# A change to a kernel

A Trainium2 kernel in raw Bass. Each change is traced through the code before it is run; then its result is given, and at the end why.

## The inputs

From the reference program:

~~~python
kernel_name = 'mk_perceiver_d2_seqx_r2_9aad09'
~~~

The reference program's inputs, by name, type and shape:

~~~text
x: float32 [16, 64, 512]
ctx_512: float32 [16, 1601, 256]
L0_xattn_Wq: float32 [512, 512]
L0_xattn_bq: float32 [512]
L0_xattn_Wk: float32 [256, 512]
L0_xattn_bk: float32 [512]
L0_xattn_Wv: float32 [256, 512]
L0_xattn_bv: float32 [512]
L0_xattn_Wo: float32 [512, 512]
L0_xattn_bo: float32 [512]
L0_attn_W_logA: float32 [16, 1, 32]
L0_attn_b_logA: float32 [16, 1]
L0_attn_W_XBC: float32 [16, 160, 32]
L0_attn_b_XBC: float32 [16, 160]
L0_attn_W_gate: float32 [16, 32, 32]
L0_attn_b_gate: float32 [16, 32]
L0_attn_W_out: float32 [512, 512]
L0_attn_b_out: float32 [512]
L0_ffn_router_w: float32 [16, 512]
L0_ffn_router_b: float32 [16]
L0_ffn_w1: float32 [2048, 512]
L0_ffn_b1: float32 [2048]
L0_ffn_w2: float32 [512, 2048]
L0_ffn_b2: float32 [512]
L1_xattn_Wq: float32 [512, 512]
L1_xattn_bq: float32 [512]
L1_xattn_Wk: float32 [256, 512]
L1_xattn_bk: float32 [512]
L1_xattn_Wv: float32 [256, 512]
L1_xattn_bv: float32 [512]
L1_attn_Wq: float32 [512, 64]
L1_attn_Wk: float32 [512, 64]
L1_attn_Wv: float32 [512, 512]
L1_ffn_w_gate: float32 [1536, 512]
L1_ffn_w_up: float32 [1536, 512]
L1_ffn_w_down: float32 [512, 1536]
~~~

## The kernel

This version passes the check below. Parts that the changes do not touch are left out, as marked.

~~~python
from contextlib import ExitStack
import numpy as np
import concourse.bass as bass
from concourse import mybir
F32 = mybir.dt.float32
BF16 = mybir.dt.bfloat16
I16 = mybir.dt.int16
U16 = mybir.dt.uint16
ALU = mybir.AluOpType
ACT = mybir.ActivationFunctionType
AX = mybir.AxisListType.X
P = 128
B, L, D = 16, 64, 512
TOK = B * L
NT = TOK // P
KD = D // P
NK, CD = 1601, 256
KC = CD // P
H, DH = 16, D // 16
NPAIR = H // 2
KTILES = [(n, min(P, NK - n)) for n in range(0, NK, P)]
CHUNKS = [(n, min(512, NK - n)) for n in range(0, NK, 512)]
NTG = 4
TGROUPS = [KTILES[4 * j:4 * j + 4] for j in range(NTG)]
QW = 401
QUARTERS = [(0, QW)] + [(QW + (QW - 1) * c, QW - 1) for c in range(3)]
# ... lines 27 to 39 left out
class Kit:
    def __init__(self, nc, d, out):
        self.nc, self.d, self.out = nc, d, out
        self.used = []
        self.stats = None
# ... lines 45 to 48 left out
        self.queries = nc.dram_tensor("q_rows", (B, P // 4, 4 * 2 * KD * L), BF16, kind="Internal").ap()
        self.scratch = {n: nc.dram_tensor(f"parts_{n}", (P, 2, WCOLS), BF16, kind="Internal").ap()
                        for n in Dequant.MATRICES}
    def sb(self, ctx, name, shape, dt=F32):
        return ctx.enter_context(self.nc.sbuf_tensor(name, shape, dt))
    def ps(self, ctx, name, shape, dt=F32):
        return ctx.enter_context(self.nc.psum_tensor(name, shape, dt))
    def sem(self, ctx, name):
        self.used.append(self.nc.alloc_semaphore(name=name))
# ... lines 58 to 68 stand in the diff
            pe.matmul(bank[:, 0:2 * P], pattern[:, 0:P], pattern, start=True, stop=True)
    def clear_semaphores(self):
        self.nc.clear_and_free_semaphores(self.used)
        self.used = []
        self.nc.all_engine_barrier()
class Norm:
    def __init__(self, k, ctx, name, x, ident, banks, xT, loaded=None, xhat=None, split=None, home=None):
# ... lines 76 to 78 left out
        if home is None:
            self.stats = k.sb(ctx, name + "_stats", [P, NT, 6]) if loaded else k.stats
# ... lines 81 to 83 left out
        else:
            self.stats = home[:, 0:6 * NT].rearrange("p (t n) -> p t n", t=NT)
# ... lines 86 to 99 left out
    def small_on_vector(self, dve):
        before = NT if self.loaded else 0
        if self.loaded:
            for t in range(NT):
                dve.wait_ge(*self.loaded(t))
                dve.bn_stats(self.stats[:, t, :], self.x[:, t, :]).then_inc(self.s_stats, 1)
            dve.wait_ge(self.s_stats, before)
        for t in range(NT):
            dve.bn_aggr(self.meanvar[:, t, :], self.stats[:, t, :]).then_inc(self.s_stats, 1)
        dve.wait_ge(self.s_stats, before + NT)
        ve, root, r, u = (self.small[:, n, :] for n in range(4))
        dve.tensor_scalar(ve, self.meanvar[:, :, 1], EPS, None, ALU.add).then_inc(self.s_var, 1)
# ... lines 112 to 118 left out
        dve.tensor_scalar(u, u, -0.5, 1.5, ALU.mult, ALU.add).then_inc(self.s_var, 1)
# ... lines 120 to 122 left out
    def hat_on_vector(self, dve, tiles):
        for t in tiles:
            dve.tensor_scalar(self.xhat[:, t, :], self.x[:, t, :], self.meanvar[:, t, 0:1],
                              self.rstd[:, t, :], ALU.subtract, ALU.mult).then_inc(self.s_hat, 1)
    def on_tensor(self, pe):
        for t in range(NT):
            self.turn_on_tensor(pe, t)
    def turn_on_tensor(self, pe, t, ready=None):
        pe.wait_ge(*(ready or (self.s_hat, t + 1)))
        if t >= len(self.banks):
            pe.wait_ge(self.s_xT, t - len(self.banks) + 1)
        for j in range(KD):
            last = pe.transpose(self.banks[t % len(self.banks)][:, j * P:(j + 1) * P],
                                self.xhat[:, t, j * P:(j + 1) * P], self.ident[:])
        last.then_inc(self.s_turned, 1)
    def on_scalar(self, nc, act):
        self.root_on_scalar(nc, act)
        for t in range(NT):
            self.turned_on_scalar(nc, act, t)
    def root_on_scalar(self, nc, act):
        act.wait_ge(self.s_var, 1)
        nc.scalar.activation(self.small[:, 1, :], self.small[:, 0, :], ACT.Sqrt).then_inc(self.s_root, 1)
    def turned_on_scalar(self, nc, act, t):
        act.wait_ge(self.s_turned, t + 1)
        for dst in (self.xT,) if self.split is None else (self.xT, self.split[0]):
# ... lines 148 to 155 stand in the diff
                              ALU.subtract).then_inc(self.s_low, 1)
class SharedNorm(Norm):
    HALF = NT // 2
# ... lines 159 to 166 left out
    def wait_turned(self, eng, tiles):
        eng.wait_ge(self.s_xT, sum(t < tiles for t in self.BY_SCALAR))
        eng.wait_ge(self.s_xT_dve, sum(t < tiles for t in self.BY_VECTOR))
    def turn_on_tensor(self, pe, t):
        if t < self.HALF:
            pe.wait_ge(self.s_hat, t + 1)
        else:
            pe.wait_ge(self.s_hat_act, t - self.HALF + 1)
        if t >= len(self.banks):
            self.wait_turned(pe, t - len(self.banks) + 1)
        for j in range(KD):
            last = pe.transpose(self.banks[t % len(self.banks)][:, j * P:(j + 1) * P],
                                self.xhat[:, t, j * P:(j + 1) * P], self.ident[:])
        last.then_inc(self.s_turned, 1)
    def on_scalar(self, nc, act):
        self.root_on_scalar(nc, act)
        act.wait_ge(self.s_shift, 1)
        for t in range(self.HALF, NT):
            nc.scalar.activation(self.xhat[:, t, :], self.x[:, t, :], ACT.Identity, bias=self.shift[:, t:t + 1],
                                 scale=self.rstd[:, t, :]).then_inc(self.s_hat_act, 1)
        for t in self.BY_SCALAR:
            act.wait_ge(self.s_turned, t + 1)
            nc.scalar.copy(self.xT[:, :, t * P:(t + 1) * P],
                           self.banks[t % len(self.banks)][:].rearrange("p (j n) -> p j n", j=KD)).then_inc(self.s_xT, 1)
# ... lines 191 to 246 left out
def cross0_batches(k, ident, tri, low, qT, wk, wv, bk, catT, bvT, wo):
    nc, d = k.nc, k.d
    with ExitStack() as ctx:
        stage = k.sb(ctx, "x0_stage", [P, 2, KC, QW])
        chi = k.sb(ctx, "x0_ctx_hi", [P, KC, NKP], BF16)
        clo = k.sb(ctx, "x0_ctx_lo", [P, KC, NKP], BF16)
        qp = k.sb(ctx, "x0_q_rows", [P, 2, 4, 2, KD, L], BF16)
# ... lines 254 to 264 left out
        sums_of = [a[:, 2 * NKT:2 * NKT + NPAIR * L].rearrange("p (a q) -> p a q", a=NPAIR) for a in homes]
        shares_of = [a[:, 2 * NKT + NPAIR * L:2 * NKT + NPAIR * L + 4 * L] for a in homes]
# ... lines 267 to 272 left out
        zero = k.sb(ctx, "x0_zero", [P, KC])
# ... lines 274 to 279 left out
        wkf = late_k[:, KD * TOK:KD * TOK + KC * KD * WKW].rearrange("p (j n) -> p j n", j=KC)
        wvf = late_p[:, 0:KC * D].rearrange("p (j n) -> p j n", j=KC)
        qf = late_p[:, KC * D:KC * D + 1024].rearrange("p (u n) -> p u n", u=2)
        bq = late_p[:, KC * D + 1024:KC * D + 1024 + KD]
        norm_home = late_p[:, KC * D + 1024 + KD:KC * D + 1024 + KD + 13 * NT]
# ... lines 285 to 289 left out
        s_x = [k.sem(ctx, f"q0_x_in{n}") for n in range(2)]
# ... lines 291 to 303 left out
        norm = Norm(k, ctx, "q0", x, ident, quarter[0:2], xT, lambda t: (s_x[t // 4], 16), xhat=x, home=norm_home)
# ... lines 305 to 333 left out
        ctxT = d["ctxT"].rearrange("b (j p) n -> p b j n", p=P)
# ... lines 335 to 342 left out
        def _(sp):
            def load_chunk(b, c, ready):
                if b >= B:
                    return
                if ready is not None:
                    sp.wait_ge(clo_done, ready)
                n0, n = QUARTERS[c]
                sp.dma_start(stage[:, c % 2, :, 0:n], ctxT[:, b, :, n0:n0 + n]).then_inc(ctx_in[c % 2], 16)
            def load_queries(b, free):
# ... lines 352 to 355 left out
                for r in range(4):
                    sp.dma_start(qp[32 * r:32 * r + 32, b % 2].rearrange("p a h m q -> p (a h m q)"),
                                 k.queries[b]).then_inc(qp_in[b % 2], 16)
            xv = d["x"].rearrange("(t p) n -> p t n", p=P)
            for n in range(2):
                sp.dma_start(x[:, 4 * n:4 * n + 4, :], xv[:, 4 * n:4 * n + 4, :]).then_inc(s_x[n], 16)
# ... lines 362 to 372 left out
            for a in range(4):
                sp.dma_start(k.queries[:, :, 512 * a:512 * a + 512].rearrange("b p n -> p b n"),
# ... lines 375 to 426 left out
        def _(pool):
# ... lines 428 to 437 left out
            def high_part(b, c, ready):
                n = QUARTERS[c][1]
                pool.wait_ge(ctx_in[c % 2], 16 * (2 * b + (c // 2 + 1)))
                pool.wait_ge(ring_full, ready)
                pool.tensor_tensor(chi[:, :, QW * c:QW * c + n], stage[:, c % 2, :, 0:n],
                                   zero[:].unsqueeze(2).broadcast_to([P, KC, n]), ALU.add).then_inc(chi_done, 1)
# ... lines 444 to 466 left out
            pool.affine_select(out=tri[:, L:P], in_=tri[:, L:P], compare_op=ALU.is_ge, fill=0.0, base=-L,
                               pattern=[[0, P - L]], channel_multiplier=1).then_inc(s_const, 1)
# ... lines 469 to 471 left out
            pool.affine_select(out=low[:, 0:L], in_=low[:, 0:L], compare_op=ALU.is_ge, fill=FAR, base=L - 1,
                               pattern=[[0, L]], channel_multiplier=-1).then_inc(s_const, 1)
# ... lines 474 to 496 left out
        def _(pe):
# ... lines 498 to 500 left out
            def project(n, b_next, g):
# ... lines 502 to 507 left out
                for i, (hl_w, src, j) in enumerate(steps):
                    if kind == "K":
                        w0 = WKW * m + ROWS * (-turned(c) % NROW)
                        n0, w = QW * c, QUARTERS[c][1]
# ... lines 512 to 517 left out
            def scores_of(b, p):
                par = b % 2
                if p == 0:
                    pe.wait_ge(qp_in[par], 64 * (b // 2 + 1))
# ... lines 522 to 622 left out
        def _(act):
            def project_hi(n, par, g):
                kind, c, m = PROJ[n]
                act.wait_ge(ring_full, g + 1)
                if kind == "K":
                    n0, w = QW * c, QUARTERS[c][1]
# ... lines 629 to 652 left out
            for b, plan in enumerate(PLANS):
                for p in range(len(plan)):
# ... lines 655 to 657 left out
                    for e, g, vector in ring_events(b, p):
# ... lines 659 to 668 left out
                        if e[0] == "out":
                            act.wait_ge(hi_done, g)
                            act.wait_ge(ring_full, g + 1)
                            nc.scalar.copy(shares_of[e[1] == B - 1], ring[g % RING][:, 4 * L:8 * L]).then_inc(hi_done, 1)
# ... lines 673 to 680 left out
        def _(dve):
# ... lines 682 to 685 left out
            def project_hi(n, par, g):
                kind, c, m = PROJ[n]
                dve.wait_ge(ring_full, g + 1)
                if kind == "K":
                    n0, w = QW * c, QUARTERS[c][1]
                    dve.tensor_scalar(kT[:, par, 0, m, n0:n0 + w], ring[g % RING][:, 0:w],
                                      bk[:, KD * turned(c) + m:KD * turned(c) + m + 1], None, ALU.add).then_inc(hi_done, 1)
# ... lines 693 to 696 left out
            def project_lo(n, par, g):
                kind, c, m = PROJ[n]
                dve.wait_ge(hi_done, g + 1)
                if kind == "K":
                    n0, w = QW * c, QUARTERS[c][1]
                    dve.scalar_tensor_tensor(
                        kT[:, par, 1, m, n0:n0 + w], ring[g % RING][:, 0:w],
                        bk[:, KD * turned(c) + m:KD * turned(c) + m + 1],
                        kT[:, par, 0, m, n0:n0 + w], ALU.add, ALU.subtract).then_inc(ring_free, 1)
                else:
                    kw = PTILES[m][1]
                    dve.tensor_tensor(v[0:kw, par, m, :, 1, :],
                                      ring[g % RING][0:kw, :].rearrange("p (h d) -> p h d", h=H),
                                      v[0:kw, par, m, :, 0, :], ALU.subtract).then_inc(ring_free, 1)
# ... lines 711 to 713 left out
            def residual(t):
# ... lines 715 to 717 left out
                dve.tensor_tensor(home_x[:, t, :], home_x[:, t, :], kept[t] if t < NT - 1 else bo,
                                  ALU.add).then_inc(x_done, 1)
# ... lines 720 to 723 left out
            def summed(g):
                dve.wait_ge(pv_done, g + 1)
                dve.tensor_reduce(sums_of[g >= LAST][:, g % NPAIR, :], pv[:, 0:2 * L].rearrange("p (s q) -> p q s", s=2), AX,
                                  ALU.add).then_inc(sum_done, 1)
# ... lines 728 to 737 left out
            dve.tensor_tensor(fold[:], half[:, :, 0, :], half[:, :, 1, :], ALU.add).then_inc(fold_set, 1)
# ... lines 739 to 746 left out
            for n, (m, c) in enumerate(qgroups):
                dve.wait_ge(s_q, n + 1)
                dve.tensor_scalar(qf[:, n % 2, :], quarter[2 + n % 2], bq[:, m:m + 1], float(DH) ** -0.5,
                                  ALU.add, ALU.mult).then_inc(s_qf, 1)
# ... lines 751 to 763 left out
            for b, plan in enumerate(PLANS):
                for p in range(len(plan)):
# ... lines 766 to 777 left out
                    for e, g, vector in ring_events(b, p):
# ... lines 779 to 787 left out
                        elif e[0] in ("tile", "bias"):
# ... lines 789 to 797 left out
                            for n, done in ((0, hi_done), (D // 2, ring_free)):
                                w = slice(n, n + D // 2)
                                dve.tensor_tensor(to[:, w], ring[g % RING][:, w], to_add[:, w], ALU.add).then_inc(done, 1)
# ... lines 801 to 811 left out
def state_space(k, ident, tri, x):
    nc, d = k.nc, k.d
    with ExitStack() as ctx:
# ... lines 815 to 829 left out
        cT = k.sb(ctx, "m_cT", [P, NPAIR, TOK])
# ... lines 831 to 860 left out
        s_x = k.sem(ctx, "m_x_full")
# ... lines 862 to 878 left out
        norm = Norm(k, ctx, "m", x, ident, banks[0:2], xT)
# ... lines 880 to 888 left out
        def _(pool):
# ... lines 890 to 893 left out
            for i in range(16):
# ... lines 895 to 898 left out
                pool.tensor_tensor(fw_parts[:, u, 0], fw[:, u], zero[:].broadcast_to([P, 1024]), ALU.add).then_inc(s_fhi, 1)
# ... lines 900 to 902 left out
        def _(sp):
# ... lines 904 to 918 left out
            def load_part(i):
                if i >= 2:
                    sp.wait_ge(s_flo, i - 1)
                if i < 8:
                    src = d["L0_ffn_w1"].rearrange("(j p) n -> p j n", p=P)[:, i // 2, 1024 * (i % 2):1024 * (i % 2) + 1024]
                    sp.dma_start(fw[:, i % 2], src).then_inc(s_fw[i % 2], 16)
                else:
                    src = d["L0_ffn_w2"].rearrange("(j p) n -> p j n", p=P)[:, 2 * (i - 8):2 * (i - 8) + 2, :]
                    sp.dma_start(fw[:, i % 2].rearrange("p (j n) -> p j n", j=2), src).then_inc(s_fw[i % 2], 16)
# ... lines 928 to 930 left out
            for i in range(16):
                for h, done in ((0, s_fhi), (1, s_flo)):
                    sp.wait_ge(done, i + 1)
                    src = fw_parts[:, i % 2, h].rearrange("p (q n) -> p q n", q=2)
# ... lines 935 to 938 left out
                    sp.dma_start(to, src).then_inc(s_fout[i % 2], 16)
# ... lines 940 to 944 left out
        def _(pe):
            def inputs(t):
# ... lines 947 to 953 left out
                last.then_inc(s_x, 1)
# ... lines 955 to 957 left out
            for t in range(NT):
                inputs(t)
                if t + 2 < NT:
                    norm.turn_on_tensor(pe, t + 2)
# ... lines 962 to 1005 left out
            for n, (t, g) in enumerate(units):
# ... lines 1007 to 1018 left out
                for a in range(4):
                    half = NS * ((a + t // 4) % 2)
                    r = slice(half, half + NS)
                    last = pe.matmul(banks[2 + 2 * (n % 2) + a % 2][:, P * (a // 2):P * (a // 2) + P],
                                     bT[r, 2 * g + a // 2, tile],
                                     cT[r, 2 * g + a // 2, tile], start=True, stop=True)
# ... lines 1025 to 1036 left out
        def _(act):
# ... lines 1038 to 1040 left out
            norm.root_on_scalar(nc, act)
            for t in range(NT):
                norm.turned_on_scalar(nc, act, t)
# ... lines 1044 to 1048 left out
            for n, (w, g, c) in enumerate(steps):
                act.wait_ge(s_p, n + 1)
                for i in range(2):
                    nc.scalar.activation((bT, cT)[w][:, 2 * g + i, 512 * c:512 * c + 512], banks[SETS[n % 3] + i],
# ... lines 1053 to 1060 left out
        def _(dve):
            norm.on_vector(dve)
            dve.wait_ge(s_w, 16 * 6)
            for t in range(NT):
                dve.wait_ge(s_x, t + 1)
                if t >= 2:
                    dve.wait_ge(s_xn, t - 1)
                dve.tensor_tensor(xb[:, t % 2, :].rearrange("p (b g n) -> p b g n", b=2, g=2), projected(t)[:, :, :, 0:P],
                                  bX[:].rearrange("p (b g n) -> p b g n", b=2, g=2), ALU.add).then_inc(s_xb, 1)
                dve.tensor_tensor(la[:, t, :].rearrange("p (b g n) -> p b g n", b=2, g=2), projected(t)[:, :, :, P:XA],
                                  bA[:].rearrange("p (b g n) -> p b g n", b=2, g=2), ALU.add).then_inc(s_la, 1)
# ... lines 1072 to 1076 left out
            dve.tensor_scalar(barred[:], tri[:].unsqueeze(1).broadcast_to([P, 4, P]), -BARRED, BARRED,
                              ALU.mult, ALU.add).then_inc(s_bar, 1)
# ... lines 1079 to 1093 left out
            for n in range(2 * KD):
                dve.wait_ge(s_g, n + 1)
                dve.tensor_scalar(gT[:, n // 2, 512 * (n % 2):512 * (n % 2) + 512], banks[4 + n % 2],
                                  bG[:, n // 2:n // 2 + 1], None, ALU.add).then_inc(s_gT, 1)
# ... lines 1098 to 1112 left out
            for n, (t, g) in enumerate(units):
# ... lines 1114 to 1116 left out
                if 4 <= n < 4 + NT:
                    dve.tensor_tensor(x[:, n - 4, :], x[:, n - 4, :], bO[:], ALU.add).then_inc(s_xo, 1)
            for n in range(len(units) - 3, len(units)):
                gated(n)
            for t in range(NT):
                dve.wait_ge(s_xo, NT)
                dve.wait_ge(s_o, t + 1)
                dve.tensor_tensor(x[:, t, :], x[:, t, :], banks[6 + t % 2][:], ALU.add).then_inc(s_out, 1)
# ... lines 1125 to 1130 left out
def block_ffn(k, ident, x, wqk, bqk):
    nc, d = k.nc, k.d
    with ExitStack() as ctx:
# ... lines 1134 to 1183 left out
        norm = Norm(k, ctx, "f", x, ident, banks[0:2], xT, xhat=xhat, split=(xs[:, 0], xs[:, 1]))
# ... lines 1185 to 1187 left out
        AHEAD = 4
# ... lines 1189 to 1222 left out
        def _(pe):
            def routed(t):
                pe.wait_ge(norm.s_xT, t + 1)
                for j in range(KD):
                    last = pe.matmul(banks[2 + 4 * (t // 4)][:, NB * (t % 4):NB * (t % 4) + NB], xT[:, j, t * P:(t + 1) * P], rw[:, j, :],
                                     start=(j == 0), stop=(j == KD - 1))
                if t % 4 == 3:
                    last.then_inc(s_r, 1)
# ... lines 1231 to 1239 stand in the diff
                if c == 0 and blk % 4 == 0:
                    pe.wait_ge(w1_in[blk // 4], 16)
                if blk == 0:
                    pe.wait_ge(norm.s_low, 4 * c + 4)
                if n in (4, 5):
                    pe.wait_ge(s_v[n - 4], 1)
                if n >= 6:
                    pe.wait_ge(s_masked, n - 5)
                for i, (hw, hx) in enumerate(TERMS):
                    for j in range(KD):
                        pe.matmul(hidden_banks[n % 6][:], w1[:, blk // 4, hw, j, blk % 4 * BW:blk % 4 * BW + BW],
                                  xs[:, hx, j, 512 * c:512 * c + 512], start=(i == 0 and j == 0), stop=False)
# ... lines 1252 to 1254 left out
                          start=False, stop=True).then_inc(s_h, 1)
            def turned_masks(c):
                pe.wait_ge(s_v[c], 12)
# ... lines 1258 to 1265 stand in the diff
            for n in range(AHEAD):
                masks(n)
            for n in range(AHEAD, len(groups)):
# ... lines 1269 to 1272 left out
                hidden(n)
# ... lines 1274 to 1283 left out
            def next_weights():
# ... lines 1285 to 1292 left out
                for m in range(KC):
# ... lines 1294 to 1296 left out
                for j in range(KD):
                    last = pe.matmul(out_banks[KD][:, KC:KC + 1], wkb[:, j, CD:CD + 1].broadcast_to([P, P]), bq[:, j:j + 1],
# ... lines 1299 to 1305 left out
        @block.scalar
        def _(act):
            def high(n):
# ... lines 1309 to 1316 stand in the diff
            for n, (blk, c) in enumerate(groups):
                act.wait_ge(s_h, n + 1)
                if n >= MASKED:
# ... lines 1320 to 1332 left out
                nc.scalar.copy(wqk[:, a, :], next_banks[a][:, 0:CD + 1]).then_inc(s_nextc, 1)
            act.wait_ge(s_next, KD + 1)
            nc.scalar.copy(bqk[:], out_banks[KD][:, 0:KC + 1]).then_inc(s_nextc, 1)
# ... lines 1336 to 1342 stand in the diff
            def tiles(c):
                return slice(4 * c, 4 * c + 4)
            def wide(a):
                return a.unsqueeze(2).broadcast_to([P, 4, NB])
            def softmax(c):
                dve.wait_ge(s_r, c + 1)
                z, p, s = logit[:, tiles(c), :], prob[:, tiles(c), :], stat[:, :, tiles(c)]
                dve.tensor_tensor(z, banks[2 + 4 * c][:, 0:4 * NB].rearrange("p (t n) -> p t n", t=4),
                                  rb[:].unsqueeze(1).broadcast_to([P, 4, NB]), ALU.add).then_inc(s_v[c], 1)
# ... lines 1352 to 1356 left out
                dve.tensor_reduce(s[:, 1], p, AX, ALU.add).then_inc(s_v[c], 1)
# ... lines 1358 to 1361 left out
            def compared(c):
                p = prob[:, tiles(c), :]
# ... lines 1364 to 1370 left out
            def beaten(c):
                dve.wait_ge(s_v[c], 8)
                dve.tensor_reduce(rank[:, 0, tiles(c), :], beats[:, 1], AX, ALU.add).then_inc(s_v[c], 1)
            def beating(c):
                dve.wait_ge(s_v[c], 8)
                dve.tensor_reduce(rank[:, 1, tiles(c), :], beats[:, 1].rearrange("p t i j -> p t j i"), AX,
                                  ALU.add).then_inc(s_v[c], 1)
            def masked_of(c):
                dve.wait_ge(s_v[c], 10)
                dve.tensor_tensor(rank[:, 2, tiles(c), :], rank[:, 0, tiles(c), :], rank[:, 1, tiles(c), :],
# ... lines 1381 to 1383 left out
                dve.scalar_tensor_tensor(mask[:, tiles(c), :], rank[:, 2, tiles(c), :], float(NB - 1 - TOPK),
                                         order[:].broadcast_to([P, 4, NB]), ALU.add, ALU.is_lt).then_inc(s_v[c], 1)
            def turned_mask(c):
                dve.wait_ge(s_mtt, c + 1)
                dve.tensor_scalar(maskT[:, 512 * c:512 * c + 512], banks[c][0:NB, :], -1.0, OFF,
# ... lines 1389 to 1397 stand in the diff
            compared(1)
            below(1)
            beaten(1)
            beating(1)
            masked_of(1)
            for n in range(len(groups)):
                if n == SECOND:
                    turned_mask(1)
                if n >= NB and n - NB < NT:
                    dve.tensor_tensor(x[:, n - NB, :], x[:, n - NB, :], b2[:], ALU.add).then_inc(s_xo, 1)
                for i in dq.fronts(n):
                    dq.front_on_vector(dve, i)
                for i in dq.turns(n):
                    dq.low_on_vector(dve, i)
            dve.wait_ge(s_xo, NT)
            for t in range(NT):
                for slot in range(len(groups) + 3 * t, len(groups) + 3 * t + 3):
                    for i in dq.fronts(slot):
                        dq.front_on_vector(dve, i)
                    for i in dq.turns(slot):
                        dq.low_on_vector(dve, i)
# ... lines 1419 to 1432 stand in the diff
def cross1_queries(k, ident, x, wqk, bqk, qk, cq, cT, cT_in, cn, cn_in):
    nc, d = k.nc, k.d
    with ExitStack() as ctx:
# ... lines 1436 to 1446 left out
        s_x = k.sem(ctx, "yq_x_done")
        norm = SharedNorm(k, ctx, "yq", x, ident, banks[0:2] + banks[4:8], xT)
        block = ctx.enter_context(nc.Block())
        kgroups = [(m, c) for c in range(2) for m in range(KC)]
        @block.sync
# ... lines 1452 to 1461 stand in the diff
        def _(pe):
            norm.on_tensor(pe)
            for n, (m, c) in enumerate(kgroups):
# ... lines 1465 to 1470 left out
                if n == KC:
# ... lines 1472 to 1481 left out
        def _(act):
            norm.on_scalar(nc, act)
        @block.vector
        def _(dve):
            def keyed_out(n):
                m, c = kgroups[n]
                dve.wait_ge(s_k, n + 1)
                dve.tensor_scalar(qk[:, 4 * c:4 * c + 4, m, :], keyed[n][:].rearrange("p (t q) -> p t q", q=P),
                                  bqk[:, m:m + 1], None, ALU.add).then_inc(s_qk, 1)
# ... lines 1491 to 1493 left out
            def value_bias(t):
                dve.tensor_tensor(x[:, t, :], x[:, t, :], bv[:], ALU.add).then_inc(s_x, 1)
# ... lines 1496 to 1506 left out
            keyed_out(3)
            dve.wait_ge(s_col, 1)
            dve.tensor_scalar(cq[:], banks[6][:, 0:NT], bqk[:, KC:KC + 1], None, ALU.add).then_inc(s_x, 1)
# ... lines 1510 to 1516 stand in the diff
        oT = k.sb(ctx, "y_oT", [P, KC * P])
        wv = k.sb(ctx, "y_wv", [P, KC, D])
        stat = k.sb(ctx, "y_stat", [P, 2, 4])
        rinv = k.sb(ctx, "y_rinv", [P, 1])
        score = k.ps(ctx, "y_score", [P, 2048])
        tb = [k.ps(ctx, f"y_turn{n}", [P, 512]) for n in range(2)]
# ... lines 1523 to 1529 stand in the diff
        s_t = k.sem(ctx, "y_turn_full")
        s_tf = k.sem(ctx, "y_turn_free")
        s_pv = k.sem(ctx, "y_pv_full")
        s_inv = k.sem(ctx, "y_inv_done")
        s_o = k.sem(ctx, "y_o_done")
        s_wo = k.sem(ctx, "y_wout_full")
        s_to = k.sem(ctx, "y_o_turned")
        s_of = k.sem(ctx, "y_oT_done")
# ... lines 1538 to 1593 stand in the diff
                    last.then_inc(s_t, 1)
                def product(j):
                    pe.wait_ge(s_tf, 4 * (u - 1) + j + 1)
                    for i, (k0, kw) in enumerate(TGROUPS[j]):
                        for s in range(2):
                            last = pe.matmul(pv[L * s:L * s + L, 0:CD], pT[0:kw, j, P * i + L * s:P * i + L * s + L],
                                             cn[0:kw, other, s, 4 * j + i, :],
                                             start=(j == 0 and i == 0), stop=(j == NTG - 1))
                    return last
                if finish:
                    pe.wait_ge(s_o, u - 1)
                    for j in range(KC):
# ... lines 1606 to 1626 stand in the diff
                    product(1)
                    turn(3)
                    product(2)
                    product(3).then_inc(s_pv, 1)
            each_tile(pe, tile)
        @block.scalar
        def _(act):
            def tile(u, par, scores, products, finish):
# ... lines 1635 to 1638 left out
                if finish:
                    act.wait_ge(s_to, u - 1)
                    nc.scalar.copy(oT[:], pv[:, CD:CD + KC * P]).then_inc(s_of, 1)
# ... lines 1642 to 1644 left out
                if scores:
                    act.wait_ge(s_m, 3 * u + 3)
                    nc.scalar.activation(prob[:, par, :], score[:, 0:NK], ACT.Exp, bias=stat[:, par, 2:3],
                                         accum_out=stat[:, par, 3:4]).then_inc(s_e, 1)
# ... lines 1649 to 1652 left out
        @block.vector
        def _(dve):
            def tile(u, par, scores, products, finish):
                if scores:
# ... lines 1657 to 1673 stand in the diff
                    dve.wait_ge(s_e, u)
                    dve.reciprocal(rinv[:], stat[:, other, 3:4]).then_inc(s_inv, 1)
                    dve.wait_ge(s_inv, u)
                    dve.wait_ge(s_pv, u)
# ... lines 1678 to 1680 left out
def self1(k, ident, low, x, wug, wd, w_in):
    nc, d = k.nc, k.d
    with ExitStack() as ctx:
# ... lines 1684 to 1698 left out
        s_s = k.sem(ctx, "s_scores_full")
# ... lines 1700 to 1707 left out
        s_x = k.sem(ctx, "s_x_done")
        norm = SharedNorm(k, ctx, "sn", x, ident, banks[0:6], xT)
# ... lines 1710 to 1721 left out
        def _(pe):
# ... lines 1723 to 1735 left out
            def scores(c):
# ... lines 1737 to 1741 left out
                last.then_inc(s_s, 1)
# ... lines 1743 to 1747 left out
            def outputs(t):
                pe.wait_ge(s_vc, t + 1)
                pe.wait_ge(s_tc, t // HALF + 1)
                if t >= 2:
                    pe.wait_ge(s_x, t - 1)
                pe.matmul(banks[2 + t % 2][:], pT[:, t, :], v[:, t, :], start=True, stop=True).then_inc(s_o, 1)
            k.keep_busy(pe, ident, banks[7], 15)
            for t in range(HALF + 2):
                norm.turn_on_tensor(pe, t)
            pe.wait_ge(s_in, 48)
            queries_keys(0)
            for t in range(HALF + 2, NT):
                norm.turn_on_tensor(pe, t)
# ... lines 1761 to 1782 left out
        def _(act):
# ... lines 1784 to 1791 left out
            norm.on_scalar(nc, act)
# ... lines 1793 to 1799 left out
        def _(dve):
# ... lines 1801 to 1805 left out
            for c in range(2):
                part = slice(HALF * c, HALF * c + HALF)
                dve.wait_ge(s_s, c + 1)
                dve.tensor_tensor(sc[:, part, :], banks[4 + c][:].rearrange("p (t n) -> p t n", t=HALF),
                                  low[:].unsqueeze(1).broadcast_to([P, HALF, P]), ALU.add).then_inc(s_sc, 1)
# ... lines 1811 to 1821 left out
            for t in range(NT):
                dve.wait_ge(s_o, t + 1)
                dve.scalar_tensor_tensor(x[:, t, :], banks[2 + t % 2][:], stat[:, 3, t:t + 1], x[:, t, :],
                                         ALU.mult, ALU.add).then_inc(s_x, 1)
                k.tile_stats(dve, x, t, (s_x, t + 1))
# ... lines 1827 to 1830 left out
class Dequant:
# ... lines 1832 to 1835 left out
    def __init__(self, k, ctx, stage):
# ... lines 1837 to 1851 left out
        for n, name in enumerate(self.MATRICES):
            src = k.d[name].rearrange("(o p) c -> p o c", p=P)
            for a in range(MF):
                j, og = (a // (MF // 4), a % (MF // 4)) if n < 2 else (a, 0)
                c0 = (j * NF if n < 2 else 512 * j) + 512 * og
                self.pieces.append((src[:, 4 * og:4 * og + 4, P * j:P * j + P], k.scratch[name][:, :, c0:c0 + 512]))
# ... lines 1858 to 1868 left out
    def on_sync(self, sp, between, other_loads):
        def load(i):
            if i >= self.SLOTS:
                sp.wait_ge(self.s_lo, i - self.SLOTS + 1)
            sp.dma_start(self.w[:, i % self.SLOTS, :].rearrange("p (o c) -> p o c", o=4),
                         self.pieces[i][0]).then_inc(self.s_in[i % self.SLOTS], 16)
# ... lines 1875 to 1886 left out
        for i in range(self.SLOTS):
            load(i)
        for i in range(self.count):
            turn(i)
            if i + self.SLOTS < self.count:
                load(i + self.SLOTS)
# ... lines 1893 to 1899 left out
    def front_on_vector(self, dve, i):
# ... lines 1901 to 1913 left out
        dve.tensor_scalar(w, w, ROUND, ROUND + 7.0, ALU.add, ALU.min).then_inc(self.s_unit, 1)
# ... lines 1915 to 1922 left out
    def low_on_vector(self, dve, i):
        dve.wait_ge(self.s_hi, i + 1)
        dve.tensor_tensor(self.parts[:, i % self.PARTS, 1, :], self.w[:, i % self.SLOTS, :],
                          self.parts[:, i % self.PARTS, 0, :], ALU.subtract).then_inc(self.s_lo, 1)
def quant_ffn(k, ident, x, wug, wd, s_w):
    nc, d = k.nc, k.d
    with ExitStack() as ctx:
# ... lines 1930 to 1972 left out
        s_x = k.sem(ctx, "g_x_done")
        s_st = k.sem(ctx, "g_stored")
        norm = Norm(k, ctx, "g", x, ident, banks, None, xhat=xhat)
# ... lines 1976 to 1980 left out
        AHEAD = 1
# ... lines 1982 to 1984 left out
        def _(sp):
            out = k.out.rearrange("(t p) n -> p t n", p=P)
            for t in range(NT):
                sp.wait_ge(s_x, t + 1)
# ... lines 1989 to 1991 left out
        def _(pool):
            pool.memset(big[:], ROUND).then_inc(s_big, 1)
            pool.wait_ge(s_peak, 1)
            pool.partition_all_reduce(peak[:, 0, 1:2], peak[:, 0, 0:1], P, bass.bass_isa.ReduceOp.max).then_inc(s_all, 1)
# ... lines 1996 to 2037 left out
        def _(act):
# ... lines 2039 to 2050 left out
            def hidden(n):
                w, m, c = groups[n]
                act.wait_ge(s_ug, n + 1)
                nc.scalar.mul((up, gate)[w][:, m, 512 * c:512 * c + 512], banks[2 + n % NB_G][:],
                              unit[:, 0, 0:1]).then_inc(s_ugc, 1)
            def rounded(dst, src, n, done):
                nc.scalar.activation(dst, src, ACT.Identity, bias=big[:], scale=unit[:, n, 1:2]).then_inc(done, 1)
# ... lines 2058 to 2091 left out
        def _(dve):
# ... lines 2093 to 2135 left out
            def chain(c):
                if 2 <= c <= MF + 1:
                    i = c - 2
                    dve.wait_ge(s_sg, i + 1)
                    dve.tensor_scalar(tmp[:, i % NB_T, :], tmp[:, i % NB_T, :], 65535.0 / 65536.0, ROUND / 65536.0,
                                      ALU.min, ALU.add).then_inc(s_s2, 1)
# ... lines 2142 to 2201 left out
            for t in range(NT):
                dve.wait_ge(s_y, t + 1)
                dve.scalar_tensor_tensor(x[:, t, :], banks[t][:], unit[:, 4, 0:1], x[:, t, :], ALU.mult,
                                         ALU.add).then_inc(s_x, 1)
# ... lines 2206 to 2224 left out
        k.stats = k.sb(ctx, "x_stats", [P, NT, 6])
# ... lines 2226 to 2238 left out
def load_small(k, pairs):
    nc = k.nc
    with ExitStack() as ctx:
# ... lines 2242 to 2244 left out
        def _(sp):
            for dst, src in pairs:
                sp.dma_start(dst[:], src).then_inc(s, 16)
# ... lines 2248 to 2265 left out
    ctx = i["ctx_512"]
# ... lines 2267 to 2310 left out
~~~

## The check

Each version is built for the chip and then run in the instruction-level simulator with its race detector on. The run must end, and the outputs must be finite and agree with the reference within bounds. A version can fail by a data race, a semaphore race, a deadlock, NaN or inf, wrong values, a read of memory that it has not written, or a refusal by the build. The simulator fills memory that was never written with NaN and refuses most reads of bytes that still belong to an earlier tile.

## Change 1, to the kernel above

~~~diff
--- before.py
+++ after.py
@@ -58,11 +58,7 @@
         return self.used[-1]
     def tile_stats(self, dve, x, t, done):
         dve.wait_ge(*done)
-        if isinstance(t, int):
-            dve.bn_stats(self.stats[:, t, :], x[:, t, :])
-        else:
-            dve.bn_stats(self.stats[:, bass.ds(t, 1), :].rearrange("p a n -> p (a n)"),
-                         x[:, bass.ds(t, 1), :].rearrange("p a n -> p (a n)"))
+        dve.bn_stats(self.stats[:, t, :], x[:, t, :])
     def keep_busy(self, pe, ident, bank, count):
         pattern = ident[:].bitcast(BF16)
         for _ in range(count):
@@ -148,8 +144,8 @@
             last = nc.scalar.copy(dst[:, :, t * P:(t + 1) * P],
                                   self.banks[t % len(self.banks)][:].rearrange("p (j n) -> p j n", j=KD))
         last.then_inc(self.s_xT, 1)
-    def low_on_vector(self, dve):
-        for t in range(NT):
+    def low_on_vector(self, dve, tiles):
+        for t in tiles:
             c = slice(t * P, (t + 1) * P)
             dve.wait_ge(self.s_xT, t + 1)
             dve.tensor_tensor(self.split[1][:, :, c], self.xT[:, :, c], self.split[0][:, :, c],
@@ -1231,9 +1227,8 @@
             norm.turn_on_tensor(pe, 0)
             norm.turn_on_tensor(pe, 1)
             pe.wait_ge(s_in, 80)
-            for t in range(NT):
-                if t + 2 < NT:
-                    norm.turn_on_tensor(pe, t + 2)
+            for t in range(NT // 2):
+                norm.turn_on_tensor(pe, t + 2)
                 routed(t)
             def hidden(n):
                 blk, c = groups[n]
@@ -1258,8 +1253,15 @@
                 for t in range(4):
                     last = pe.transpose(banks[c][0:NB, P * t:P * t + P], mask[:, 4 * c + t, :], ident[:])
                 last.then_inc(s_mtt, 1)
-            for n in range(AHEAD - 1):
-                hidden(n)
+            hidden(0)
+            norm.turn_on_tensor(pe, 6)
+            routed(4)
+            hidden(1)
+            norm.turn_on_tensor(pe, 7)
+            routed(5)
+            routed(6)
+            hidden(2)
+            routed(7)
             turned_masks(0)
             hidden(AHEAD - 1)
             pe.wait_ge(s_mtc, 1)
@@ -1309,8 +1311,9 @@
                 blk, c = groups[n]
                 act.wait_ge(s_masked, n + 1)
                 nc.scalar.copy(h[:, 0, blk, 512 * c:512 * c + 512], masked[:, n % MASKED, :]).then_inc(s_hhi, 1)
-            norm.on_scalar(nc, act)
             for c in range(2):
+                for t in range(6 * c, 2 * c + 6):
+                    norm.turned_on_scalar(nc, act, t)
                 act.wait_ge(s_v[c], 3)
                 nc.scalar.activation(prob[:, 4 * c:4 * c + 4, :], logit[:, 4 * c:4 * c + 4, :], ACT.Exp).then_inc(s_e, 1)
             act.wait_ge(s_in, 80)
@@ -1336,7 +1339,7 @@
         @block.vector
         def _(dve):
             norm.on_vector(dve)
-            norm.low_on_vector(dve)
+            norm.low_on_vector(dve, range(NT // 2))
             dve.wait_ge(s_in, 80)
             dve.wait_ge(s_low, 1)
             dve.tensor_reduce(order[:, 0, :], lower[:], AX, ALU.add).then_inc(s_order, 1)
@@ -1389,9 +1392,11 @@
                                   ALU.add, ALU.mult).then_inc(s_mtc, 1)
             softmax(0)
             compared(0)
+            norm.low_on_vector(dve, range(NT // 2, 6))
             below(0)
             beaten(0)
             beating(0)
+            norm.low_on_vector(dve, range(6, NT))
             masked_of(0)
             softmax(1)
             turned_mask(0)
@@ -1419,14 +1424,15 @@
                 dve.wait_ge(s_y, t + 1)
                 dve.tensor_tensor(x[:, t, :], x[:, t, :], out_banks[t][:], ALU.add).then_inc(s_out, 1)
                 k.tile_stats(dve, x, t, (s_out, t + 1))
+NCT = 3
 def cross1(k, ident, x, wqk, bqk):
     nc, d = k.nc, k.d
     with ExitStack() as ctx:
         qk = k.sb(ctx, "y_qk", [P, NT, KC, P])
         cq = k.sb(ctx, "y_cq", [P, NT])
-        cT = k.sb(ctx, "y_ctxT", [P, 2, 2, KC, NK])
+        cT = k.sb(ctx, "y_ctxT", [P, NCT, 2, KC, NK])
         cn = k.sb(ctx, "y_ctx", [P, 2, 2, len(KTILES), CD])
-        cT_in = [k.sem(ctx, f"y_ctxT_in{n}") for n in range(2)]
+        cT_in = [k.sem(ctx, f"y_ctxT_in{n}") for n in range(NCT)]
         cn_in = [k.sem(ctx, f"y_ctx_in{n}") for n in range(2)]
         cross1_queries(k, ident, x, wqk, bqk, qk, cq, cT, cT_in, cn, cn_in)
         cross1_batches(k, ident, x, qk, cq, cT, cT_in, cn, cn_in)
@@ -1452,10 +1458,10 @@
         def _(sp):
             ctxT = d["ctxT"].rearrange("b (j p) n -> p b j n", p=P)
             sp.dma_start(bv[:], d["L1_xattn_bv"].partition_broadcast(P)).then_inc(s_in, 16)
-            for u in range(2):
+            for u in range(NCT):
                 for s in range(2):
                     sp.dma_start(cT[:, u, s], ctxT[:, 2 * u + s]).then_inc(cT_in[u], 16)
-                for s in range(2):
+                for s in range(2 if u < 2 else 0):
                     sp.dma_start(cn[:, u, s].rearrange("p t c -> p (t c)"), d["ctx"][2 * u + s]).then_inc(cn_in[u], 16)
             sp.wait_ge(s_in, 16)
         @block.tensor
@@ -1510,7 +1516,6 @@
 def cross1_batches(k, ident, x, qk, cq, cT, cT_in, cn, cn_in):
     nc, d = k.nc, k.d
     with ExitStack() as ctx:
-        qs = k.sb(ctx, "y_qs", [P, 2, KC, P])
         prob = k.sb(ctx, "y_prob", [P, 2, NK])
         pT = k.sb(ctx, "y_pT", [P, NTG, 512])
         o = k.sb(ctx, "y_o", [P, CD])
@@ -1523,7 +1528,6 @@
         pv = k.ps(ctx, "y_pv", [P, 512])
         wb = k.ps(ctx, "y_wout", [P, 512])
         s_w = k.sem(ctx, "y_w_in")
-        qs_in = [k.sem(ctx, f"y_qs_in{n}") for n in range(2)]
         s_s = k.sem(ctx, "y_scores_done")
         s_m = k.sem(ctx, "y_stat_step")
         s_e = k.sem(ctx, "y_exp_done")
@@ -1538,56 +1542,42 @@
         s_x = k.sem(ctx, "y_x_done")
         block = ctx.enter_context(nc.Block())
         ctxT = d["ctxT"].rearrange("b (j p) n -> p b j n", p=P)
-        ctxN = d["ctx"].rearrange("b p n -> p b n")
         @block.sync
         def _(sp):
-            def load(u, par, ready):
-                sp.wait_ge(s_s, ready)
-                sp.dma_start(qs[:, par], qk[:, bass.ds(u, 1)].rearrange("p a j q -> p (a j) q")).then_inc(qs_in[par], 16)
-                for s in range(2):
-                    src = ctxT[:, bass.ds(2 * u + s, 1)].rearrange("p a j n -> p (a j) n")
-                    sp.dma_start(cT[:, par, s], src).then_inc(cT_in[par], 16)
-                sp.wait_ge(s_pv, ready)
-                for s in range(2):
-                    src = ctxN[:, bass.ds(2 * u + s, 1)].rearrange("p a n -> p (a n)")
-                    sp.dma_start(cn[:, par, s].rearrange("p t c -> p (t c)"), src).then_inc(cn_in[par], 16)
+            def load_turned(u):
+                sp.wait_ge(s_s, u - NCT + 1)
+                for h in range(2):
+                    sp.dma_start(cT[:, u % NCT, h], ctxT[:, 2 * u + h]).then_inc(cT_in[u % NCT], 16)
+            def load_rows(u):
+                sp.wait_ge(s_pv, u - 1)
+                for h in range(2):
+                    sp.dma_start(cn[:, u % 2, h].rearrange("p t c -> p (t c)"), d["ctx"][2 * u + h]).then_inc(cn_in[u % 2], 16)
             sp.dma_start(wv[:], d["L1_xattn_Wv"].rearrange("(j p) n -> p j n", p=P)).then_inc(s_w, 16)
-            with sp.Fori(0, (NT - 2) // 2) as i:
-                for a in range(2):
-                    load(2 * i + 2 + a, a, 2 * i + 1 + a)
+            for u in range(2, NT):
+                if u + 1 < NT:
+                    load_turned(u + 1)
+                load_rows(u)
             sp.wait_ge(s_w, 16)
         def each_tile(eng, do):
-            do(0, 0, True, False, False)
-            do(1, 1, True, True, False)
-            do(2, 0, True, True, True)
-            do(3, 1, True, True, True)
-            with eng.Fori(0, (NT - 4) // 2) as i:
-                for a in range(2):
-                    do(2 * i + 4 + a, a, True, True, True)
-            do(NT, NT % 2, False, True, True)
-            do(NT + 1, (NT + 1) % 2, False, False, True)
+            for u in range(NT + 2):
+                do(u, u % 2, u < NT, 1 <= u <= NT, u >= 2)
         @block.tensor
         def _(pe):
             def tile(u, par, scores, products, finish):
                 other = 1 - par
                 if scores:
-                    n_in = 32 * (u // 2 + 1) if isinstance(u, int) else 16 * (u + (1 if par else 2))
-                    n_q = None if isinstance(u, int) else 8 * (u - (1 if par else 0))
-                    queries = qk[:, u] if isinstance(u, int) else qs[:, par]
-                    if not isinstance(u, int):
-                        pe.wait_ge(qs_in[par], n_q)
-                    pe.wait_ge(cT_in[par], n_in)
+                    pe.wait_ge(cT_in[u % NCT], 32 * (u // NCT + 1))
                     if products:
                         pe.wait_ge(s_e, u)
                     for c, (n0, w) in enumerate(CHUNKS):
                         for s in range(2):
                             for j in range(KC):
                                 last = pe.matmul(score[L * s:L * s + L, 512 * c:512 * c + w],
-                                                 queries[:, j, L * s:L * s + L], cT[:, par, s, j, n0:n0 + w],
+                                                 qk[:, u, j, L * s:L * s + L], cT[:, u % NCT, s, j, n0:n0 + w],
                                                  start=(j == 0), stop=(j == KC - 1))
                     last.then_inc(s_s, 1)
                 def turn(j):
-                    if j >= 2 or not (isinstance(u, int) and u == 1):
+                    if j >= 2 or u > 1:
                         pe.wait_ge(s_tf, 4 * (u - 1) + j - 1)
                     for i, (k0, kw) in enumerate(TGROUPS[j]):
                         last = pe.transpose(tb[j % 2][0:kw, P * i:P * i + P], prob[:, other, k0:k0 + kw], ident[:])
@@ -1606,21 +1596,20 @@
                         last = pe.transpose(pv[:, CD + P * j:CD + P * j + P], o[:, P * j:P * j + P], ident[:])
                     last.then_inc(s_to, 1)
                 if products:
-                    n_in = 32 * ((u - 1) // 2 + 1) if isinstance(u, int) else 16 * (u + (1 if par else 0))
                     pe.wait_ge(s_e, u)
-                    pe.wait_ge(cn_in[other], n_in)
+                    pe.wait_ge(cn_in[other], 32 * ((u - 1) // 2 + 1))
                     turn(0)
                     turn(1)
                 if finish:
                     pe.wait_ge(s_w, 16)
                     pe.wait_ge(s_of, u - 1)
-                    if not (isinstance(u, int) and u == 2):
+                    if u > 2:
                         pe.wait_ge(s_x, u - 2)
                     for j in range(KC):
                         last = pe.matmul(wb[:], oT[:, P * j:P * j + P], wv[:, j, :], start=(j == 0), stop=(j == KC - 1))
                     last.then_inc(s_wo, 1)
                 if products:
-                    if not (isinstance(u, int) and u == 1):
+                    if u > 1:
                         pe.wait_ge(s_o, u - 1)
                     product(0)
                     turn(2)
@@ -1657,17 +1646,13 @@
                     dve.wait_ge(s_s, u + 1)
                     dve.tensor_reduce(stat[:, par, 0:1], score[:, 0:NK], AX, ALU.max).then_inc(s_m, 1)
                     dve.wait_ge(s_m, 3 * u + 1)
-                    share = cq[:, u:u + 1] if isinstance(u, int) else cq[:, bass.ds(u, 1)]
+                    share = cq[:, u:u + 1]
                     dve.tensor_tensor(stat[:, par, 1:2], stat[:, par, 0:1], share, ALU.add).then_inc(s_m, 1)
                     dve.wait_ge(s_m, 3 * u + 2)
                     dve.tensor_tensor(stat[:, par, 2:3], share, stat[:, par, 1:2], ALU.subtract).then_inc(s_m, 1)
                 if finish:
                     dve.wait_ge(s_wo, u - 1)
-                    if isinstance(u, int):
-                        xt = x[:, u - 2, :]
-                    else:
-                        xt = x[:, bass.ds(u - 2, 1), :].rearrange("p a n -> p (a n)")
-                    dve.tensor_tensor(xt, xt, wb[:], ALU.add).then_inc(s_x, 1)
+                    dve.tensor_tensor(x[:, u - 2, :], x[:, u - 2, :], wb[:], ALU.add).then_inc(s_x, 1)
                     k.tile_stats(dve, x, u - 2, (s_x, u - 1))
                 if products:
                     other = 1 - par
~~~

### Trace

1. The hunks in order.
- `Kit.tile_stats`: drops the branch for a register `t`; touches `stats` and `x`.
- `Norm.low_on_vector`: takes `tiles`; touches `xT`, `split`, `s_low`.
- block_ffn PE: the first loop shrinks to t = 0..3 with turns 2..5; turns 6 and 7 and `routed(4..7)` are woven between `hidden(0..2)`. Banks 0, 1, 2 and 6; `s_turned`, `s_r`.
- block_ffn ACT: `norm.on_scalar(nc, act)` goes; `turned_on_scalar` is called for t 0..5, then for t 6..7.
- block_ffn DVE: low parts in three pieces: 0..3, 4..5, 6..7.
- cross1: `cT` goes from 2 to `NCT = 3` slots, `cT_in` to three semaphores.
- cross1_queries SP: preloads three `cT` slots and two `cn` slots.
- cross1_batches: `qs` and `qs_in` go; the register loops become Python loops; `cT[:, u % NCT]`, counts 32·(u // 3 + 1); `xt` becomes a plain slice.

2. `tile_stats`. Every printed caller passes an int: `t` in block_ffn and self1, and `u - 2` in cross1, where u now comes from Python `range`. The plain slice `[P, 6]` from `[P, 512]` is the form the passing int branch used. Closed.

3. `low_on_vector`. Each call waits `s_xT, t + 1`, and the three pieces cover 0..7 in increasing order, so `s_low` still climbs to 8 in tile order. `hidden` waits `4 * c + 4`: 4 for the first half, met by the first piece, and 8 for the second, met after the third. Closed as a count.

4. PE order in block_ffn. Turns 0 and 1, then (turn 2, routed 0), (3, 1), (4, 2), (5, 3), then hidden(0), turn 6, routed(4), hidden(1), turn 7, routed 5, 6, hidden(2), routed 7. Turn t waits `s_hat >= t + 1`, and for t >= 2 `s_xT >= t - 1`, since there are two banks: turn 5 needs 4, turn 6 needs 5, turn 7 needs 6. `routed(t)` waits `s_xT >= t + 1`. `s_r` is raised at t = 3 and t = 7, as softmax(0) and softmax(1) need. No cycle inside PE so far, provided ACT delivers `s_xT`. The `groups` table and the hidden bank table are left out, so the banks of hidden(0..2) against banks 0, 1, 2 and 6 cannot be checked here.

5. ACT order in block_ffn. Trip c = 0 gives `range(0, 6)`, then the wait on `s_v[0] >= 3` and an Exp; trip c = 1 gives `range(6, 8)`, then `s_v[1] >= 3`. All eight tiles are covered once. PE needs `s_xT` 5 and 6 for turns 6 and 7, and both come from trip 0. DVE's softmax(0) needs `s_r = 1`, from routed(3), which needs `s_xT = 4`. The copies themselves are well ordered.

6. What went with the removed call? `Norm.on_scalar` did two things:
`self.root_on_scalar(nc, act)`
`for t in range(NT): self.turned_on_scalar(nc, act, t)`.
Only the second part is put back. `root_on_scalar` waits `s_var >= 1`, takes `ACT.Sqrt` of `small[:, 0]` into `small[:, 1]`, and does `.then_inc(self.s_root, 1)`. Is it called anywhere else for norm "f"? The ACT body runs from `def high(n)` straight into the new `for c in range(2)` with no line between; the part before the first turned copy is fully printed, and no root call is there. `turned_on_scalar` begins with `act.wait_ge(self.s_turned, t + 1)` and computes no root. By contrast, state_space, which also splits the work, prints `norm.root_on_scalar(nc, act)` before its turned loop.

7. Who needs the root? `small_on_vector` names `ve, root, r, u`, with root being `small[:, 1]`. The lines between its first `s_var` increment and the `-0.5, 1.5` step are left out, so the wait on `s_root` is not printed. `s_root` has one printed increment, the root's own, and the root is computed across engines, so a DVE wait on `s_root` must stand there for the passing code to be ordered. In block_ffn `norm.on_vector(dve)` comes first on DVE and must produce `rstd` before `hat_on_vector` raises `s_hat`.

8. The chain by hand, semaphores at their start.
- DVE: `bn_aggr`, then `ve` raises `s_var` to 1, then the wait for `s_root >= 1`.
- ACT: first instruction waits `s_turned >= 1`; `s_root` stays 0.
- PE: `norm.turn_on_tensor(pe, 0)` waits `s_hat >= 1`; `s_turned` stays 0.
- DVE raises `s_hat` only after the root.

Could a later ACT line supply the increment? Lines after the two Exps are left out, but ACT cannot reach them: ACT sits at `s_turned >= 1`, which needs PE, which needs `s_hat`, which needs DVE, which needs `s_root`. An increment further down the same ACT stream would not break the cycle. The Trainium skill's page on debugging hangs names an unsatisfiable set of semaphore waits as a cause of a hang.

If DVE did not wait, it would read a `small[:, 1]` that nothing in this norm has written, a different failure. The semaphore's existence makes the wait the reading to hold.

9. cross1 slots. Preload fills u = 0, 1, 2 with 32 each. `load_turned(3)` waits `s_s >= 1`, so slot 0 is free after tile 0's scores; tile 3 waits `cT_in[0] >= 64`, and tile 6 waits 96. The last load, u = 7, waits `s_s >= 5`, which frees slot 1 from tile 4, and tile 7 waits `cT_in[1] >= 96`. At most one slot refill is in flight per semaphore. `cn`: u = 2 waits `s_pv >= 1`, product tile 3 waits `cn_in[0] >= 64`. SP never needs a later tile than PE can give. Closed.

10. The other cross1 edits. `each_tile` gives u = 0 (scores only), 1 (scores, products), 2..7 all, 8 products and finish, 9 finish only, as before. `qk[:, u]` is written in cross1_queries, before this block, and read from SBUF as a stationary operand; the removed `qs` copy takes its `qs_in` waits with it. `turn(j)` skips its wait for u = 1, j < 2, as before.

11. Space. `cT` grows by 2·2·1601·4 = 25,616 bytes and `qs` gives back 2,048. Residents in cross1_queries include `cT` 76,848, `cn` 53,248, `qk` 8,192, `x` 16,384 and `wqk` about 4,112, with `xT` and a hat buffer perhaps 32,768. That is about 191,500, below the usable space of about 208 KiB by some 21 KB, but other allocations are left out, so the total cannot be formed. A refusal is possible and not shown.

12. Weighing. The dropped `root_on_scalar` starves `s_root` in block_ffn on every schedule and closes a wait cycle over ACT, PE and DVE before cross1 is reached. A space refusal would come earlier but rests on unseen lines, as does a bank clash with the hidden groups. The forecast is a hang.

Verdict before the run: it deadlocks (chance of passing: 4 in 100).

### Result

The version deadlocked.

~~~text
DeadlockException: Deadlock detected!
simulate(): machine quiescent with 57 timeline(s) still parked — deadlock:
  core 0 I-18061: parked on SemWait { wait: SyncWait { sync_type: semaphore, id: 199, ant_name: Some("w_high"), wait_mode: sem_ge_imm, wait_value: Some(1), wait_reg: None }, receive_overhead_ns: 0 }
  core 0 I-18387: parked on SemWait { wait: SyncWait { sync_type: semaphore, id: 221, ant_name: Some("f_h_hi_done"), wait_mode: sem_ge_imm, wait_value: Some(1), wait_reg: None }, receive_overhead_ns: 35 }
  core 0 I-18454: parked on SemWait { wait: SyncWait { sync_type: semaphore, id: 232, ant_name: Some("f_xhat_done"), wait_mode: sem_ge_imm, wait_value: Some(1), wait_reg: None }, receive_overhead_ns: 29 }
[cut]
~~~

## Trying a fix

Steps 6 to 8 found it: ACT never calls norm.root_on_scalar. The printed part of the message fits: I-18454 waits f_xhat_done for 1, PE's turn 0; w_high and f_h_hi_done, both for 1, likely wait further down. The message is cut, so the waits of ACT and DVE are not shown.

~~~diff
--- before.py
+++ after.py
@@ -1312,4 +1312,5 @@
                 act.wait_ge(s_masked, n + 1)
                 nc.scalar.copy(h[:, 0, blk, 512 * c:512 * c + 512], masked[:, n % MASKED, :]).then_inc(s_hhi, 1)
+            norm.root_on_scalar(nc, act)
             for c in range(2):
                 for t in range(6 * c, 2 * c + 6):
~~~

The root call waits s_var for 1, which DVE raises without ACT, and raises s_root before the first s_turned wait, so DVE can form rstd, s_hat rises and PE turns tile 0. It adds no allocation, and the build already passed. What remains is a second fault that the hang hid: the banks of hidden(0) to hidden(2) beside turns and routed groups, or the cross1 slot counts, which the trace closed. The left-out bank table is the main risk. Chance of passing: 80 in 100.

The patched version passed the check.

The run confirms the cure: with the root taken before the turned copies the check passes, so the hang hid no second fault that the simulator finds. The patch gives up no part of the change and adds no wait beyond the root's own. The other hunks passed together; none was tested alone, and the patched version was not run on a chip. That `w_high` and `f_h_hi_done` wait further down remains a likely reading of left-out lines.

## Why change 1 failed

The deciding rule comes from the code: a wait whose only increment is gone is never met. Before the change, `norm.on_scalar(nc, act)` protected these lines: its body ran `self.root_on_scalar(nc, act)` ahead of every turned copy. A chip would likely hang too (not run): the Trainium skill's page on debugging hangs lists unsatisfiable semaphore waits as a cause.

The trace in hindsight. The forecast of a deadlock was right, and by the real cause. Step 6 decided it, by listing what `Norm.on_scalar` had done beyond the turned copies; step 8 closed the cycle. Recounted: `cT` 76,848 bytes, its growth 25,616, `cn` 53,248, and the `cT_in` counts 64 and 96 all hold.

Steps 7 and 8 rested on an unprinted DVE wait on `s_root`; the printed part of the message shows no such wait, but the hang and its end with the root call bear it out. Steps 4 and 11 left open the banks of `hidden(0..2)` and the space total. The failing version was built, so space is settled; the patched version, the same but for one line, passes, so the simulator finds no fault in the banks or in cross1.

To carry over. When a change replaces a call by an inlined part of its body, list every increment the call made that some wait still needs, and find each one in the new code, on its engine ahead of the first wait that depends on it, directly or through other engines.
